# A change to a kernel

A Trainium2 kernel in raw Bass. Each change is traced through the code before it is run; then its result is given, and at the end why.

## The inputs

From the reference program:

~~~python
kernel_name = 'mk_prb_d2_jaxref_r8_964d70'
~~~

The reference program's inputs, by name, type and shape:

~~~text
L0_attn_x: float32 [4, 1024, 128]
L0_attn_W_qkv: float32 [384, 128]
L0_ffn_gate_w: float32 [8, 128]
L0_ffn_gate_b: float32 [8]
L0_ffn_up_w: float32 [8, 408, 128]
L0_ffn_up_b: float32 [8, 408]
L0_ffn_gp_w: float32 [8, 408, 128]
L0_ffn_gp_b: float32 [8, 408]
L0_ffn_down_w: float32 [8, 128, 408]
L0_ffn_down_b: float32 [8, 128]
L1_attn_basis_w: float32 [64, 128]
L1_attn_core: float32 [64, 64]
L1_attn_head_residual: float32 [16, 64, 64]
L1_attn_v_w: float32 [128, 128]
L1_attn_v_b: float32 [128]
L1_attn_o_w: float32 [128, 128]
L1_attn_o_b: float32 [128]
L1_ffn_Wg: float32 [8, 128]
L1_ffn_W1: float32 [8, 352, 128]
L1_ffn_W2: float32 [8, 128, 352]
L1_ffn_W3: float32 [8, 352, 128]
~~~

## The kernel

This version passes the check below. Parts that the changes do not touch are left out, as marked.

~~~python
from contextlib import ExitStack
import numpy as np
import concourse.bass as bass
from concourse import mybir
F32 = mybir.dt.float32
F16 = mybir.dt.float16
BF16 = mybir.dt.bfloat16
I32 = mybir.dt.int32
U32 = mybir.dt.uint32
ALU = mybir.AluOpType
ACT = mybir.ActivationFunctionType
AX = mybir.AxisListType
P = 128
D = 128
BATCH, SEQ = 4, 1024
NT = BATCH * SEQ // P
# ... lines 17 to 21 left out
NTILE = 72
NSLOT = NTILE * P
HEADS, RANK, HD = 16, 64, 8
OUT_USES = 2
HG = 4
NG = BATCH * HEADS // HG
DMA_RING = 4096
EPS = 1e-5
BIG = 1e30
# ... lines 31 to 47 stand in the diff
        def sb(name, shape, dt=F32):
            return ctx.enter_context(nc.sbuf_tensor(name, shape, dt))
        def dram(name, shape, dt=F32):
            return nc.dram_tensor(name, shape, dt).ap()
        def sem(name):
            return ctx.enter_context(nc.semaphore(name))
        PS = ctx.enter_context(nc.psum_tensor("PS", [P, 8, 512], F32))
        slots_in = [dram("slots_in0", [NSLOT, D]), dram("slots_in1", [NSLOT, D])]
        slots_out = [dram("slots_out0", [NSLOT, D]), dram("slots_out1", [NSLOT, D])]
        X = sb("X", [P, NT, D])
        XN = sb("XN", [P, NT, D])
        ident = sb("ident", [P, P])
        before = sb("before", [P, P])
# ... lines 61 to 68 left out
        tile_no = sb("tile_no", [P, NTILE])
# ... lines 70 to 72 left out
        w_top = [[sb("w_top%d_%d" % (l, c), [P, NT]) for c in range(2)] for l in range(2)]
        slot = [[sb("slot%d_%d" % (l, c), [P, NT], I32) for c in range(2)] for l in range(2)]
        expert_of = [sb("expert_of%d" % l, [P, NTILE], I32) for l in range(2)]
# ... lines 76 to 80 left out
        gat = sb("gat", [P, 4, D])
        ARENA = 30400
        arena = sb("arena", [P, ARENA])
# ... lines 84 to 93 left out
        prob = carve(2 * SEQ).rearrange("p (k c) -> p k c", k=2)
        probT = carve(2 * SEQ).rearrange("p (k c) -> p k c", k=2)
        at[0] = 12800
        RT = [carve(NT * NE).rearrange("p (n e) -> p n e", e=NE) for _ in range(6)]
        stats = RT[0].rearrange("p n e -> p (n e)")[:, 0:NT * 6].rearrange("p (n c) -> p n c", c=6)
        core = RT[1].rearrange("p n e -> p (n e)")[0:RANK, 0:2 * RANK].rearrange("p (c s) -> p c s", c=2)
        head_mean = RT[2].rearrange("p n e -> p (n e)")[0:RANK, 0:RANK]
        r_map = carve(NTILE * NE).rearrange("p (j e) -> p j e", e=NE)
        at[0] = work
        both = carve(2 * F0).rearrange("p (c f) -> p c f", c=2)
        pre = carve(2 * F0).rearrange("p (k f) -> p k f", k=2)
        hid = carve(2 * F0).rearrange("p (k f) -> p k f", k=2)
# ... lines 106 to 121 left out
        y1 = XN
        wq = sb("wq", [P, 3 * D + NE])
        gb = sb("gb", [P, NE])
        heads_fixed = sb("heads_fixed", [P, 2, HG * RANK])
        q_fixed = heads_fixed[:, 0, :].rearrange("p (k t) -> p k t", k=2)
        nmax = sb("nmax", [P, 2])
        den = sb("den", [P, 2])
        rden = sb("rden", [P, 2])
        wv1 = sb("wv1", [P, D + NE])
        basis = sb("basis", [P, P])
# ... lines 132 to 135 left out
        heads = sb("heads", [P, HEADS, RANK])
# ... lines 137 to 140 left out
        junk = gat[:].rearrange("p a b -> p (a b)").bitcast(BF16).rearrange("p (k c) -> p k c", k=2)
# ... lines 142 to 155 left out
        loaded_w1 = S("loaded_w1")
        W1_LOADS = 11
        loaded_moe = [S("loaded_moe0"), S("loaded_moe1")]
        zeroed = S("zeroed")
        names = ("stats mv var sd rstd xs_ready xn_ready xn_t xt_ready proj ev_act ev_dve route route_act "
                 "route_pe routed scattered xe_t xeT_ready up_done pre_ready hid_ready hid_t "
                 "hidT_ready dn_done ye_ready gat_used half_sum both_ready").split()
        L = [{n: S(n + str(l)) for n in names} for l in range(2)]
        for l in range(2):
            for n in ("xe_loaded", "ye_stored", "gathered"):
                L[l][n] = [S(n + "%d_%d" % (l, k)) for k in range(2)]
        q_ready, s_done, max_done, exp_done, p_t, pT_dve, pT_act, pv_done, rden_done, x_att0 = (
            S(n) for n in "q_ready s_done max_done exp_done p_t pT_dve pT_act pv_done rden_done x_att0".split())
        def moe_sp(sp, l):
            s = L[l]
            sp.wait_ge(s["scattered"], 16 * 2 * NT)
            def load(j, k):
                if not known_below(j, 2):
                    sp.wait_ge(s["xe_t"], j - 1)
                sp.dma_start(xe[:, k, :], slots_in[l][bass.ds(j * P, P), :]).then_inc(s["xe_loaded"][k], 16)
            def store(j, k):
                sp.wait_ge(s["ye_ready"], j + 1)
                sp.dma_start(slots_out[l][bass.ds(j * P, P), :], ye[:, k, :]).then_inc(s["ye_stored"][k], 16)
            def step(j, k):
                if not (isinstance(j, int) and j >= NTILE - 2):
                    load(j + 2, k)
                if not known_below(j, 2):
# ... lines 183 to 189 stand in the diff
            s = L[l]
            pool.wait_ge(s["routed"], 1)
            pool.wait_ge(s["xn_ready"], NT)
            for n in range(NT):
                for c in range(2):
                    pool.indirect_dma_start(
                        out=slots_in[l], out_offset=bass.IndirectOffsetOnAxis(ap=slot[l][c][:, n:n + 1], axis=0),
                        in_=XN[:, n, :], in_offset=None).then_inc(s["scattered"], 16)
            for k in range(2):
                pool.wait_ge(s["ye_stored"][k], 16 * (NTILE // 2))
            for n in range(NT):
                if n >= 2:
                    pool.wait_ge(s["gat_used"], n - 1)
                for c in range(2):
                    pool.indirect_dma_start(
                        out=gat[:, 2 * (n % 2) + c, :], out_offset=None, in_=slots_out[l],
                        in_offset=bass.IndirectOffsetOnAxis(ap=slot[l][c][:, n:n + 1], axis=0),
                    ).then_inc(s["gathered"][n % 2], 16)
        def proj_pe(pe, l):
            s = L[l]
# ... lines 210 to 214 left out
            def project(n, k):
                pe.wait_ge(s["xt_ready"], n + 1)
                if not known_below(n, 2):
                    pe.wait_ge(s["ev_act"], n - 1)
                    pe.wait_ge(s["ev_dve"], n - 1)
# ... lines 220 to 228 left out
            def step(n, k):
                if not (isinstance(n, int) and n == NT - 1):
# ... lines 231 to 247 stand in the diff
                    pe.wait_ge(exp_done, n - 1)
                b = sequence_of(n)
                for c in range(2):
                    mm = pe.matmul(PS[:, 2 * k + c, :], q_fixed[:, k, :], kT[:, bass.ds(b * TB + 4 * c, 4), :],
                                   start=True, stop=True)
                mm.then_inc(s_done, 1)
            def turn(n, k):
                pe.wait_ge(exp_done, n + 1)
                if not known_below(n, 1):
                    pe.wait_ge(pT_dve, n)
                    pe.wait_ge(pT_act, n)
                for c in range(TB):
                    mm = pe.transpose(PS[:, 4 + c // 4, (c % 4) * P:(c % 4 + 1) * P],
                                      prob[:, k, c * P:(c + 1) * P], ident[:])
                    if c % 4 == 3:
                        mm.then_inc(p_t, 1)
            def values(n, k):
                pe.wait_ge(pT_dve, n + 1)
                pe.wait_ge(pT_act, n + 1)
                if not known_below(n, 2):
                    pe.wait_ge(x_att0, n - 1)
                b = sequence_of(n)
                for c in range(TB):
                    mm = pe.matmul(PS[:, 6 + k, 0:D], probT[:, k, c * P:(c + 1) * P],
# ... lines 272 to 291 stand in the diff
                    pe.wait_ge(s["xeT_ready"], j)
                pe.transpose(PS[:, 4, 0:P], xe[:, k, :], ident[:]).then_inc(s["xe_t"], 1)
            def up(j, k):
# ... lines 295 to 299 left out
                e = pe.value_load(expert_of[l][0:1, bass.ds(j, 1)], min_val=0, max_val=NE - 1)
                for c in range(2):
                    mm = pe.matmul(PS[:, 2 * k + c, 0:FW], xeT[:, k, :], w_in[:, bass.ds(e, 1), c * FW:(c + 1) * FW],
# ... lines 303 to 313 left out
            def down(j, k):
                pe.wait_ge(s["hidT_ready"], j + 1)
                if not known_below(j, 2):
                    pe.wait_ge(s["ye_ready"], j - 1)
                e = pe.value_load(expert_of[l][0:1, bass.ds(j, 1)], min_val=0, max_val=NE - 1)
                for c, m in enumerate(chunks):
                    mm = pe.matmul(PS[:, 6 + k, 0:D], hidT[0:m, k, c, :], w_dn[0:m, bass.ds(e, 1), c, :],
                                   start=(c == 0), stop=(c == len(chunks) - 1))
                mm.then_inc(s["dn_done"], 1)
            def step(j, k):
                last = isinstance(j, int) and j >= NTILE - 2
                if not (last and j == NTILE - 1):
                    up(j + 1, 1 - k)
                if not last:
                    turn_in(j + 2, k)
                turn_hidden(j, k)
                if not known_below(j, 1):
                    down(j - 1, 1 - k)
# ... lines 332 to 338 stand in the diff
            act.wait_ge(s["var"], 1)
            act.activation(std[:], std[:], ACT.Sqrt).then_inc(s["sd"], 1)
        def proj_act(act, l):
            s = L[l]
# ... lines 343 to 347 left out
            def copy_kq(n, k):
                act.wait_ge(s["proj"], n + 1)
                if l == 1:
                    act.activation(lat[:, bass.ds(n * P, P)], PS[:, 2 + k, 0:P], ACT.Copy)
                    act.activation(lat_hi[:, bass.ds(n * P, P)], PS[:, 2 + k, 0:P], ACT.Copy).then_inc(s["ev_act"], 1)
                    return
                act.activation(kT[:, bass.ds(n, 1), :], PS[:, 2 + k, 0:P], ACT.Copy)
                act.activation(qT[:, bass.ds(n, 1), :], PS[:, 2 + k, P:2 * P], ACT.Copy,
                               scale=float(D) ** -0.5).then_inc(s["ev_act"], 1)
            def step(n, k):
                if not (isinstance(n, int) and n == NT - 1):
# ... lines 359 to 373 stand in the diff
                act.activation(q_fixed[:, k, :], qT[:, bass.ds(n, 1), :], ACT.Copy).then_inc(q_ready, 1)
            def exps(n, k):
                act.wait_ge(max_done, n + 1)
                if not known_below(n, 2):
                    act.wait_ge(p_t, 2 * (n - 1))
                    act.wait_ge(rden_done, n - 1)
                act.activation(prob[:, k, :], PS[:, 2 * k:2 * k + 2, :].rearrange("p a b -> p (a b)"), ACT.Exp,
                               bias=nmax[:, k:k + 1], accum_out=den[:, k:k + 1]).then_inc(exp_done, 1)
            def copy_pT(n, k):
                act.wait_ge(p_t, 2 * n + 2)
                if not known_below(n, 2):
# ... lines 385 to 400 stand in the diff
            def copy_xeT(j, k):
                act.wait_ge(s["xe_t"], j + 1)
# ... lines 403 to 405 left out
            def silu(j, k):
                if l == 1:
                    act.wait_ge(s["up_done"], j + 1)
                    if not known_below(j, 2):
                        act.wait_ge(s["hid_ready"], j - 1)
                    act.activation(pre[:, k, 0:FW], PS[:, 2 * k, 0:FW], ACT.Silu).then_inc(s["pre_ready"], 1)
                    return
                act.wait_ge(s["pre_ready"], j + 1)
                if not known_below(j, 2):
                    act.wait_ge(s["hid_t"], j - 1)
                act.activation(hid[:, k, 0:FW], pre[:, k, 0:FW], ACT.Silu).then_inc(s["hid_ready"], 1)
            def copy_hidT(j, k):
# ... lines 418 to 423 left out
                else:
                    act.activation(hidT[0:96, k, 2, :], PS[0:96, 5, 2 * P:3 * P], ACT.Copy)
                    act.activation(hidT[:, k, 0:2, :].rearrange("p a b -> p (a b)"), PS[:, 5, 0:2 * P],
# ... lines 427 to 441 stand in the diff
                ins = dve.bn_stats(stats[:, n, :], X[:, n, :])
            ins.then_inc(s["stats"], 1)
            dve.wait_ge(s["stats"], 1)
            for n in range(NT):
                ins = dve.bn_aggr(mean_var[:, n, :], stats[:, n, :])
            ins.then_inc(s["mv"], 1)
            dve.wait_ge(s["mv"], 1)
            dve.tensor_scalar(std[:], mean_var[:, :, 1], EPS, None, ALU.add).then_inc(s["var"], 1)
# ... lines 450 to 452 left out
        def proj_dve(dve, l):
            s = L[l]
            def normalise(n, k):
                if not known_below(n, 2):
                    dve.wait_ge(s["xn_t"], n - 1)
                for dst, done in ((xn_fixed[:, k, :], "xs_ready"), (XN[:, bass.ds(n, 1), :], "xn_ready")):
                    dve.tensor_scalar(dst, X[:, bass.ds(n, 1), :], mean_var[:, bass.ds(n, 1), 0],
                                      rstd[:, bass.ds(n, 1)], ALU.subtract, ALU.mult).then_inc(s[done], 1)
            def copy_v(n, k):
                dve.wait_ge(s["proj"], n + 1)
                if l == 1:
                    dve.tensor_tensor(v9[:, bass.ds(n, 1), :, 0:HD],
                                      PS[:, 4 + k, 0:D].rearrange("p (o h c) -> p o h c", o=1, h=HEADS),
                                      vb[:].rearrange("p (o h c) -> p o h c", o=1, h=HEADS), ALU.add)
                    dve.tensor_copy(lg1[:, bass.ds(n, 1), :], PS[:, 4 + k, D:D + NE].unsqueeze(1))
                    dve.wait_ge(s["ev_act"], n + 1)
                    dve.tensor_tensor(lat_lo[0:RANK, bass.ds(n * P, P)], PS[0:RANK, 2 + k, 0:P],
                                      lat_hi[0:RANK, bass.ds(n * P, P)], ALU.subtract).then_inc(s["ev_dve"], 1)
                    return
                dve.tensor_copy(v_lg[:, bass.ds(n, 1), :], PS[:, 4 + k, 0:D + NE]).then_inc(s["ev_dve"], 1)
            def step(n, k):
                if not (isinstance(n, int) and n >= NT - 2):
                    normalise(n + 2, k)
# ... lines 476 to 482 stand in the diff
            def link(ins):
                count[0] += 1
                ins.then_inc(s["route"], 1)
                dve.wait_ge(s["route"], count[0])
# ... lines 487 to 490 left out
            rel, ex, tmp, hot1, chosen, hot2 = RT
            top, first, second, e2, z, tot = r_small
            dve.wait_ge(s["ev_dve"], NT)
            dve.wait_ge(loaded_w0, 16 * 7)
            logits = v_lg[:, :, D:D + NE] if l == 0 else lg1[:]
            if l == 0:
                link(dve.tensor_tensor(tmp[:], logits, over_tiles(gb), ALU.add))
                logits = tmp[:]
            link(dve.tensor_reduce(top[:], logits, AX.X, ALU.max))
            dve.tensor_tensor(rel[:], logits, wide(top), ALU.subtract).then_inc(s["route_act"], 1)
            dve.wait_ge(s["route_act"], 2)
            link(dve.tensor_reduce(z[:], ex[:], AX.X, ALU.add))
# ... lines 503 to 509 left out
            dve.tensor_reduce(second[:], ex[:], AX.X, ALU.max).then_inc(s["route_act"], 1)
# ... lines 511 to 515 left out
            dve.tensor_tensor(chosen[:], hot1[:], hot2[:], ALU.add).then_inc(s["route_pe"], 1)
# ... lines 517 to 537 left out
            link(dve.tensor_reduce(n_tiles[:], rel[:].rearrange("p n e -> p (n e)").rearrange("p (e n) -> p e n", e=NE),
                                   AX.X, ALU.add))
            cur, nxt = n_tiles, upto
            for shift in (1, 2, 4):
                link(dve.tensor_copy(nxt[:, 0:shift], cur[:, 0:shift]))
                link(dve.tensor_tensor(nxt[:, shift:], cur[:, shift:], cur[:, 0:NE - shift], ALU.add))
# ... lines 544 to 546 left out
            link(dve.tensor_scalar(nxt[:], nxt[:], float(P), None, ALU.mult))
            link(dve.tensor_tensor(src[:], src[:], over_tiles(nxt), ALU.add))
            link(dve.tensor_tensor(r_map[:], tile_no[:].unsqueeze(2).to_broadcast([P, NTILE, NE]),
                                   ends[:].unsqueeze(1).to_broadcast([P, NTILE, NE]), ALU.is_ge))
            link(dve.tensor_reduce(r_tile[:], r_map[:], AX.X, ALU.add))
            link(dve.tensor_scalar(expert_of[l][:], r_tile[:], float(NE - 1), None, ALU.min))
            for c, hot in enumerate((hot1, hot2)):
                link(dve.tensor_tensor(rel[:], hot[:], src[:], ALU.mult))
                link(dve.tensor_reduce(tot[:], rel[:], AX.X, ALU.add))
                ins = dve.tensor_copy(slot[l][c][:], tot[:])
# ... lines 557 to 563 stand in the diff
                    dve.wait_ge(exp_done, n - 1)
                dve.tensor_reduce(nmax[:, k:k + 1], PS[:, 2 * k:2 * k + 2, :], AX.XY, ALU.max,
                                  negate=True).then_inc(max_done, 1)
            def copy_pT(n, k):
                dve.wait_ge(p_t, 2 * n + 1)
                if not known_below(n, 2):
                    dve.wait_ge(pv_done, n - 1)
                dve.tensor_copy(probT[:, k, 0:512], PS[:, 4, :]).then_inc(pT_dve, 1)
            def add(n, k):
                dve.wait_ge(exp_done, n + 1)
                dve.reciprocal(rden[:, k:k + 1], den[:, k:k + 1]).then_inc(rden_done, 1)
                dve.wait_ge(rden_done, n + 1)
                dve.wait_ge(pv_done, n + 1)
# ... lines 577 to 590 stand in the diff
            dve.wait_ge(loaded_moe[l], 16 * 4)
            def biased_product(j, k):
                if l == 1:
# ... lines 594 to 596 left out
                    dve.tensor_tensor(hid[:, k, 0:FW], pre[:, k, 0:FW], PS[:, 2 * k + 1, 0:FW],
                                      ALU.mult).then_inc(s["hid_ready"], 1)
                    return
                e = dve.value_load(expert_of[l][0:1, bass.ds(j, 1)], min_val=0, max_val=NE - 1)
# ... lines 601 to 603 left out
                dve.tensor_tensor(both[:], PS[:, 2 * k:2 * k + 2, 0:FW],
                                  b_in[:, bass.ds(e, 1), :].rearrange("p o (c f) -> p (o c) f", c=2),
                                  ALU.add).then_inc(s["both_ready"], 1)
# ... lines 607 to 609 left out
                dve.tensor_tensor(pre[:, k, :], both[:, 0, :], both[:, 1, :], ALU.mult).then_inc(s["pre_ready"], 1)
            def add_bias(j, k):
                if l == 1:
                    dve.wait_ge(s["dn_done"], j + 1)
                    if not known_below(j, 2):
                        dve.wait_ge(s["ye_stored"][k], 16 * turn_of(j))
                    dve.tensor_copy(ye[:, k, :], PS[:, 6 + k, 0:D]).then_inc(s["ye_ready"], 1)
                    return
                e = dve.value_load(expert_of[l][0:1, bass.ds(j, 1)], min_val=0, max_val=NE - 1)
                dve.wait_ge(s["dn_done"], j + 1)
                if not known_below(j, 2):
                    dve.wait_ge(s["ye_stored"][k], 16 * turn_of(j))
                dve.tensor_tensor(ye[:, k, :].unsqueeze(1), PS[:, 6 + k, 0:D].unsqueeze(1), b_dn[:, bass.ds(e, 1), :],
                                  ALU.add).then_inc(s["ye_ready"], 1)
            def step(j, k):
                if not (isinstance(j, int) and j == NTILE - 1):
                    biased_product(j + 1, 1 - k)
# ... lines 627 to 645 stand in the diff
            S(n) for n in ("x_att1 aux_full aux_free lt_hi_done lt_ready head_fixed v_ready score_done exp1_done "
                           "pv1_done oT_ready max_ready shiftT_ready shift_loaded0 shift_loaded1 y_done y_ready y_t "
# ... lines 648 to 655 left out
        def uses_before(q):
            return BEFORE + STEP_USES * q - (LT_USES if isinstance(q, int) and q == NG - 1 else 0)
        def group_of(q):
            if isinstance(q, int):
# ... lines 660 to 662 left out
        def has(q, lead):
            return not (isinstance(q, int) and q + lead > NG - 1)
        def aux_bank(parity, offset):
            return 6 + (BEFORE + STEP_USES * parity + offset) % 2
        def head_matrices_dve(dve):
            c = [0]
            def link(ins):
                c[0] += 1
                ins.then_inc(hm_ready, 1)
                dve.wait_ge(hm_ready, c[0])
            dve.memset(heads[RANK:P, :, :], 0.0)
            link(dve.tensor_reduce(head_mean[:], heads[0:RANK, :, :].rearrange("p h s -> p s h"), AX.X, ALU.add))
            link(dve.tensor_tensor(core[:, 0, :], core[:, 0, :], core[:, 1, :], ALU.add))
            link(dve.tensor_scalar(core[:, 0, :], core[:, 0, :], 0.5 / HEADS, None, ALU.mult))
            link(dve.scalar_tensor_tensor(out=core[:, 0, :], in0=head_mean[:], scalar=-1.0 / HEADS,
                                          in1=core[:, 0, :], op0=ALU.mult, op1=ALU.add))
            link(dve.tensor_tensor(heads[0:RANK, :, :], heads[0:RANK, :, :],
                                   core[:, 0, :].unsqueeze(1).to_broadcast([RANK, HEADS, RANK]), ALU.add))
        def prepare1_dve(dve):
            dve.memset(lat_lo[RANK:RANK + 2, :], 1.0).then_inc(const1, 1)
# ... lines 683 to 686 left out
        def stand_alone(eng, counter):
            eng.sem_inc(counter, 1)
        def attention1_pe(pe):
            pe.wait_ge(hm_ready, 5)
            pe.wait_ge(L[1]["ev_act"], NT)
            pe.wait_ge(L[1]["ev_dve"], NT)
            pe.wait_ge(L[1]["routed"], 1)
# ... lines 694 to 718 left out
            def scores(q, k, j, h):
                b, _ = group_of(q)
                n = q * (TB * HG) + j * HG + h
                if j == 0 and h == 0:
                    pe.wait_ge(shift_loaded[k], 16 * (turn_of(q) + 1))
                if not known_below(n, 2):
                    pe.wait_ge(exp1_done, n - 1)
                keys = bass.ds(b * SEQ + j * P, P)
                for c, width in enumerate([min(512, (TB - j) * P), (TB - j) * P - 512]):
                    if width <= 0:
                        continue
                    where = PS[:, 2 * (h % 2) + c, 0:width]
                    queries = slice(j * P + 512 * c, j * P + 512 * c + width)
                    pe.matmul(where, lat_hi[:, keys], lt_hl[:, k, h, queries], start=True, stop=False)
                    mm = pe.matmul(where, lat_lo[0:RANK + 2, keys], lt_hm[0:RANK + 2, k, h, queries],
                                   start=False, stop=(c == 1))
                    if c == 0:
                        mm = pe.matmul(where[:, 0:P], ident16[:], late16[:], start=False, stop=True)
                mm.then_inc(score_done, 1)
            def values(q, k, j):
                pe.wait_ge(exp1_done, q * (TB * HG) + (j + 1) * HG)
                if j == 0:
                    pe.wait_ge(v_ready, q + 1)
                    if not known_below(q, 1):
                        pe.wait_ge(oT_ready, q)
                for c in range(2):
                    lo, hi = max(j * P, 512 * c), 512 * (c + 1)
                    if lo >= hi:
                        continue
                    for h in range(HG):
                        v0 = (j * HG + h) * (HD + 1)
                        mm = pe.matmul(PS[32 * h:32 * h + 32, 4 + c, lo - 512 * c:hi - 512 * c],
                                       v_rows[:, k, v0:v0 + 32], prob1[j % 2][:, h, lo - j * P:hi - j * P],
                                       start=(j == 0), stop=(j == TB - 1 or (c == 0 and j == 3)),
                                       tile_position=(0, 32 * h))
                mm.then_inc(pv1_done, 1)
# ... lines 755 to 763 left out
            def step(q, k):
                u = uses_before(q)
                n = 0
                for j in range(TB):
                    for h in range(HG):
                        scores(q, k, j, h)
# ... lines 770 to 773 left out
                    if j > 0:
                        values(q, k, j - 1)
                values(q, k, TB - 1)
# ... lines 777 to 784 left out
            for q in range(2):
                latent_heads(q, q, q * LT_USES, lambda o: 6 + o % 2)
# ... lines 787 to 793 stand in the diff
            def turn(n, k):
                pe.wait_ge(y_ready, n + 1)
# ... lines 796 to 798 left out
            def product(n, k):
                pe.wait_ge(yT_ready, n + 1)
                if not known_below(n, 2):
                    pe.wait_ge(x_att1, n - 1)
                pe.matmul(PS[:, 2 + k, 0:D], yT[:, k, :], ow[:], start=True, stop=True).then_inc(o_done, 1)
            def step(n, k):
                if not (isinstance(n, int) and n == NT - 1):
# ... lines 806 to 812 stand in the diff
            act.wait_ge(L[1]["ev_dve"], NT)
            def fix_heads(q, k):
# ... lines 815 to 817 left out
                act.activation(heads_fixed[:, k, :].rearrange("p (h s) -> p h s", h=HG),
                               heads[:, bass.ds(g * HG, HG), :], ACT.Copy).then_inc(head_fixed, 1)
            def fix_values(q, k):
# ... lines 821 to 823 left out
                act.activation(v_fixed[k], v9[:, bass.ds(b * TB, TB), bass.ds(g * HG, HG), :],
                               ACT.Copy).then_inc(v_ready, 1)
            def latent_hi(q, k, u, bank):
                for pair in range(2):
                    for c in range(2):
                        o = 2 * pair + c
                        act.wait_ge(aux_full, u + o + 1)
                        for half in range(2):
                            rows = slice(64 * half, 64 * half + 64)
                            ins = act.activation(lt_hl[rows, k, 2 * pair + half, c * 512:(c + 1) * 512],
                                                 PS[rows, bank(o), :], ACT.Copy)
                        ins.then_inc(lt_hi_done, 1)
            def exps(q, k, j, h):
                n = q * (TB * HG) + j * HG + h
                act.wait_ge(score_done, n + 1)
                if h == 0 and not (isinstance(q, int) and q * TB + j < 2):
                    act.wait_ge(pv1_done, q * TB + j - 1)
                width = (TB - j) * P
                act.activation(prob1[j % 2][:, h, 0:width],
                               PS[:, 2 * (h % 2):2 * (h % 2) + 2, :].rearrange("p a b -> p (a b)")[:, 0:width],
                               ACT.Exp, scale=RANK ** -0.5).then_inc(exp1_done, 1)
            def step(q, k):
                for j in range(TB):
                    for h in range(HG):
                        exps(q, k, j, h)
# ... lines 849 to 855 left out
                    fix_values(q + 2, k)
            for q in range(2):
# ... lines 858 to 864 stand in the diff
            def fix(n, k):
                if not known_below(n, 2):
                    act.wait_ge(y_t, n - 1)
                act.activation(y_fixed[:, k, :], y1[:, bass.ds(n, 1), :], ACT.Copy).then_inc(y_ready, 1)
# ... lines 869 to 873 left out
            def step(n, k):
                if not (isinstance(n, int) and n >= NT - 2):
                    fix(n + 2, k)
# ... lines 877 to 883 stand in the diff
                for pair in range(2):
                    for c in range(2):
                        o = 2 * pair + c
                        cols = slice(c * 512, (c + 1) * 512)
                        dve.wait_ge(lt_hi_done, LT_USES * q + o + 1)
                        for half in range(2):
                            h = 2 * pair + half
                            rows, others = slice(64 * half, 64 * half + 64), slice(64 - 64 * half, 128 - 64 * half)
                            ins = dve.tensor_tensor(lt_hl[others, k, h, cols], PS[rows, bank(o), :],
                                                    lt_hl[rows, k, h, cols], ALU.subtract)
                        ins.then_inc(aux_free, 1)
                for h in range(HG):
                    rows = slice(64 * (h % 2), 64 * (h % 2) + 64)
                    ins = dve.tensor_copy(lt_hm[0:RANK, k, h, :], lt_hl[rows, k, h, :])
                ins.then_inc(lt_ready, 1)
            def block(q, k, u, bank, n):
# ... lines 900 to 903 left out
                if column < TB:
# ... lines 905 to 907 left out
                    ins = dve.tensor_tensor_reduce(junk[:, bank - 6, 0:width], PS[:, bank, 0:width], late[:, 512 - width:512],
                                                   1.0, -3e38, ALU.add, ALU.max, accum)
                else:
                    ins = dve.tensor_reduce(accum, PS[:, bank, 0:width], AX.X, ALU.max)
                ins.then_inc(aux_free, 1)
            def prepare_shift(q, k):
                dve.wait_ge(aux_free, uses_before(q - 1) + MAX_USES if not isinstance(q, int) or q > 0
# ... lines 915 to 918 left out
                dve.tensor_scalar(shift[:, k, 0, :, :], m[:, :, 0:TB], -1.0 / SHIFT, None,
                                  ALU.mult).then_inc(max_ready, 1)
                dve.wait_ge(max_ready, 3 * q + 2)
                dve.scalar_tensor_tensor(out=shift[:, k, 1, :, :], in0=shift[:, k, 0, :, :], scalar=-SHIFT,
                                         in1=m[:, :, 0:TB], op0=ALU.mult, op1=ALU.subtract).then_inc(max_ready, 1)
            def copy_shiftT(q, k, u, bank):
                dve.wait_ge(aux_full, u + 1)
                if not known_below(q, 2):
                    dve.wait_ge(shift_loaded[k], 16 * turn_of(q))
                dve.tensor_copy(shiftT[:, k, :], PS[0:2 * HG * TB, bank, 0:P // 2].bitcast(F16))\
                   .then_inc(aux_free, 1)
            def outputs(q, u, bank):
                b, g = group_of(q)
                for o in range(OUT_USES):
                    dve.wait_ge(aux_full, u + o + 1)
                    o4 = PS[:, bank(o), :].rearrange("p (i h c) -> p i h c", i=4, h=HG)
                    dve.reciprocal(rden1[:, o, :, :], o4[:, :, :, HD]).then_inc(chain1, 1)
                    dve.wait_ge(chain1, OUT_USES * q + o + 1)
                    ins = dve.tensor_tensor(
                        y1[:, bass.ds(b * TB + 4 * o, 4), bass.ds(g * HG * HD, HG * HD)]
                        .rearrange("p i (h c) -> p i h c", h=HG), o4[:, :, :, 0:HD],
                        rden1[:, o, :, :].unsqueeze(3).to_broadcast([P, 4, HG, HD]), ALU.mult)
                    ins.then_inc(aux_free, 1)
            def step(q, k):
# ... lines 943 to 956 left out
                latent_lo(q, q, q * LT_USES, lambda o: 6 + o % 2)
            for n in range(MAX_USES):
# ... lines 959 to 965 stand in the diff
                dve.wait_ge(o_done, n + 1)
                dve.tensor_tensor(o_tmp[:, k, :], PS[:, 2 + k, 0:D], ob[:], ALU.add).then_inc(y_done, 1)
# ... lines 968 to 974 stand in the diff
                stand_alone(sp, passed_sp)
# ... lines 976 to 982 stand in the diff
            sp.dma_start(X[:], a["x"].rearrange("(n p) d -> p n d", p=P)).then_inc(loaded_x, 16)
            sp.dma_start(ident[:], a["ident"]).then_inc(loaded_w0, 16)
            sp.dma_start(wq[:], a["wqkvg"]).then_inc(loaded_w0, 16)
            sp.dma_start(gb[:], a["gate_b"].partition_broadcast(P)).then_inc(loaded_w0, 16)
            sp.dma_start(before[:], a["before"]).then_inc(loaded_w0, 16)
            sp.dma_start(iota_e[:], a["iota_e"].partition_broadcast(P)).then_inc(loaded_w0, 16)
            sp.dma_start(steps128[:], a["steps128"].partition_broadcast(P)).then_inc(loaded_w0, 16)
            sp.dma_start(tile_no[:], a["tile_no"].partition_broadcast(P)).then_inc(loaded_w0, 16)
            for dst, name in ((wv1, "wv1"), (basis, "basis"), (ow, "ow"), (core, "core"), (late, "late"),
                              (late16, "late16"), (ident16, "ident16"), (identh, "identh")):
                sp.dma_start(dst[:], a[name]).then_inc(loaded_w1, 16)
            sp.dma_start(heads[0:RANK, :, :], a["heads"]).then_inc(loaded_w1, 16)
            for dst, name in ((vb, "v_b"), (ob, "o_b")):
                sp.dma_start(dst[:], a[name].partition_broadcast(P)).then_inc(loaded_w1, 16)
            sp.dma_start(w_in[:], a["w_in0"]).then_inc(loaded_moe[0], 16)
            sp.dma_start(b_in[:], a["b_in0"].partition_broadcast(P)).then_inc(loaded_moe[0], 16)
            sp.dma_start(b_dn[:], a["b_dn0"].partition_broadcast(P)).then_inc(loaded_moe[0], 16)
            sp.dma_start(w_dn[0:102, :, :, :], a["w_dn0"]).then_inc(loaded_moe[0], 16)
            moe_sp(sp, 0)
            sp.wait_ge(L[0]["ye_ready"], NTILE)
            sp.dma_start(w_in[:, :, 0:2 * F1], a["w_in1"]).then_inc(loaded_moe[1], 16)
            first = 0
            for c, m in enumerate(CH1):
                sp.dma_start(w_dn[0:m, :, c, :], a["w_dn1"][:, first:first + m, :].rearrange("e f d -> f e d"))\
                    .then_inc(loaded_moe[1], 16)
                first += m
            attention1_sp(sp)
            moe_sp(sp, 1)
            sp.wait_ge(L[1]["gat_used"], NT)
            sp.dma_start(out.rearrange("(n p) d -> p n d", p=P), X[:]).then_inc(S("stored"), 16)
            sp.wait_ge(S("stored"), 16)
        @block.gpsimd
        def _(pool):
            nc.gpsimd.memset(gat[:], 0.0).then_inc(S("zero_tile"), 1)
            pool.wait_ge(S("zero_tile"), 1)
            for l in range(2):
                pool.dma_start(slots_in[l].rearrange("(p n c) d -> p n (c d)", p=P, c=4),
                               gat[:].rearrange("p a b -> p (a b)").unsqueeze(1)
                               .to_broadcast([P, NTILE // 4, 4 * D])).then_inc(zeroed, 16)
# ... lines 1022 to 1024 left out
        @block.tensor
        def _(pe):
# ... lines 1027 to 1036 stand in the diff
            moe_pe(pe, 1)
        @block.scalar
        def _(act):
# ... lines 1040 to 1047 stand in the diff
            attention1_act(act)
            moe_act(act, 1)
# ... lines 1050 to 1072 stand in the diff
def laid_out(i):
    f32 = np.float32
# ... lines 1075 to 1087 left out
    a["core"] = np.stack([i["L1_attn_core"], i["L1_attn_core"].T], 1)
# ... lines 1089 to 1100 left out
def kernel(**inputs):
# ... lines 1102 to 1105 left out
    ins = {n[3:]: nc.dram_tensor(n, v.shape, mybir.dt.from_np(v.dtype), kind="ExternalInput").ap()
# ... lines 1107 to 1111 left out
~~~

## The check

Each version is built for the chip and then run in the instruction-level simulator with its race detector on. The run must end, and the outputs must be finite and agree with the reference within bounds. A version can fail by a data race, a semaphore race, a deadlock, NaN or inf, wrong values, a read of memory that it has not written, or a refusal by the build. The simulator fills memory that was never written with NaN and refuses most reads of bytes that still belong to an earlier tile.

## Change 1, to the kernel above

~~~diff
--- before.py
+++ after.py
@@ -31,17 +31,19 @@
 SHIFT = 16.0
 def known_below(i, bound):
     return isinstance(i, int) and i < bound
+def known(i, value):
+    return isinstance(i, int) and i == value
 def turn_of(j):
     return j // 2 if isinstance(j, int) else j >> 1
 def sequence_of(n):
     return n // TB if isinstance(n, int) else (n >> (TB.bit_length() - 1)).with_bounds(min_val=0, max_val=BATCH - 1)
-def tile_loop(eng, count, body, peel=2, tail=2):
-    for i in range(peel):
+def tile_loop(eng, start, end, body, peel=2, tail=2):
+    for i in range(start, start + peel):
         body(i, i % 2)
-    with eng.Fori(peel // 2, (count - tail) // 2) as pair:
+    with eng.Fori((start + peel) // 2, (end - tail) // 2) as pair:
         body(2 * pair, 0)
         body(2 * pair + 1, 1)
-    for i in range(count - tail, count):
+    for i in range(end - tail, end):
         body(i, i % 2)
 def two_layers(nc, a, out):
     with ExitStack() as ctx:
@@ -183,7 +185,7 @@
                     store(j - 2, k)
             load(0, 0)
             load(1, 1)
-            tile_loop(sp, NTILE, step)
+            tile_loop(sp, 0, NTILE, step)
             store(NTILE - 2, 0)
             store(NTILE - 1, 1)
         def route_pool(pool, l):
@@ -231,17 +233,20 @@
                     transpose(n + 1, 1 - k)
                 project(n, k)
             transpose(0, 0)
-            tile_loop(pe, NT, step)
+            tile_loop(pe, 0, NT, step)
         def route_pe(pe, l):
             s = L[l]
             pe.wait_ge(s["route_pe"], 1)
             chosen = RT[4][:].rearrange("p n e -> p (n e)")
             pe.matmul(PS[:, 4, 0:NT * NE], before[:], chosen, start=True, stop=True)
             pe.matmul(PS[:, 5, 0:NT * NE], ones[:], chosen, start=True, stop=True).then_inc(s["route_pe"], 1)
-        def attention0_pe(pe):
-            pe.wait_ge(L[0]["ev_act"], NT)
-            pe.wait_ge(L[0]["ev_dve"], NT)
-            pe.wait_ge(L[0]["routed"], 1)
+        def attention0_pe(pe, first, end):
+            if first == 0:
+                pe.wait_ge(L[0]["ev_act"], NT)
+                pe.wait_ge(L[0]["ev_dve"], NT)
+                pe.wait_ge(L[0]["routed"], 1)
+            else:
+                pe.wait_ge(L[0]["ye_ready"], NTILE)
             def scores(n, k):
                 pe.wait_ge(q_ready, n + 1)
                 if not known_below(n, 2):
@@ -272,20 +277,20 @@
                                    v_lg[:, bass.ds(b * TB + c, 1), 0:D], start=(c == 0), stop=(c == TB - 1))
                 mm.then_inc(pv_done, 1)
             def step(n, k):
-                if not (isinstance(n, int) and n == NT - 1):
+                if not known(n, end - 1):
                     scores(n + 1, 1 - k)
                 turn(n, k)
-                if not known_below(n, 1):
+                if not known(n, first):
                     values(n - 1, 1 - k)
-            scores(0, 0)
-            tile_loop(pe, NT, step)
-            values(NT - 1, 1)
+            scores(first, 0)
+            tile_loop(pe, first, end, step)
+            values(end - 1, 1)
         def moe_pe(pe, l):
             s = L[l]
             FW, chunks = (F0, CH0) if l == 0 else (F1, CH1)
             pe.wait_ge(loaded_moe[l], 16 * 4)
             pe.wait_ge(s["routed"], 1)
-            pe.wait_ge(x_att0 if l == 0 else x_att1, NT)
+            pe.wait_ge(x_att0, NT // 2) if l == 0 else pe.wait_ge(x_att1, NT)
             def turn_in(j, k):
                 pe.wait_ge(s["xe_loaded"][k], 16 * (turn_of(j) + 1))
                 if not known_below(j, 1):
@@ -332,7 +337,7 @@
             turn_in(0, 0)
             up(0, 0)
             turn_in(1, 1)
-            tile_loop(pe, NTILE, step)
+            tile_loop(pe, 0, NTILE, step)
             down(NTILE - 1, 1)
         def norm_act(act, l):
             s = L[l]
@@ -359,15 +364,16 @@
                     copy_xnT(n + 1, 1 - k)
                 copy_kq(n, k)
             copy_xnT(0, 0)
-            tile_loop(act, NT, step)
+            tile_loop(act, 0, NT, step)
         def route_act(act, l):
             s = L[l]
             act.wait_ge(s["route_act"], 1)
             act.activation(RT[1][:], RT[0][:], ACT.Exp).then_inc(s["route_act"], 1)
             act.wait_ge(s["route_act"], 3)
             act.activation(r_small[3][:], r_small[2][:], ACT.Exp).then_inc(s["route_act"], 1)
-        def attention0_act(act):
-            act.wait_ge(L[0]["ev_act"], NT)
+        def attention0_act(act, first, end):
+            if first == 0:
+                act.wait_ge(L[0]["ev_act"], NT)
             def copy_q(n, k):
                 if not known_below(n, 2):
                     act.wait_ge(s_done, n - 1)
@@ -385,16 +391,15 @@
                     act.wait_ge(pv_done, n - 1)
                 act.activation(probT[:, k, 512:1024], PS[:, 5, :], ACT.Copy).then_inc(pT_act, 1)
             def step(n, k):
-                last = isinstance(n, int) and n >= NT - 2
-                if not (last and n == NT - 1):
+                if not (known(n, end - 2) or known(n, end - 1)):
+                    copy_q(n + 2, k)
+                if not known(n, end - 1):
                     exps(n + 1, 1 - k)
-                if not last:
-                    copy_q(n + 2, k)
                 copy_pT(n, k)
-            copy_q(0, 0)
-            copy_q(1, 1)
-            exps(0, 0)
-            tile_loop(act, NT, step)
+            copy_q(first, 0)
+            copy_q(first + 1, 1)
+            exps(first, 0)
+            tile_loop(act, first, end, step)
         def moe_act(act, l):
             s = L[l]
             FW, chunks = (F0, CH0) if l == 0 else (F1, CH1)
@@ -427,15 +432,15 @@
                                    ACT.Copy).then_inc(s["hidT_ready"], 1)
             def step(j, k):
                 last = isinstance(j, int) and j >= NTILE - 2
-                if not (last and j == NTILE - 1):
-                    silu(j + 1, 1 - k)
                 if not last:
                     copy_xeT(j + 2, k)
                 copy_hidT(j, k)
+                if not (last and j == NTILE - 1):
+                    silu(j + 1, 1 - k)
             copy_xeT(0, 0)
             copy_xeT(1, 1)
             silu(0, 0)
-            tile_loop(act, NTILE, step)
+            tile_loop(act, 0, NTILE, step)
         def norm_dve(dve, l):
             s = L[l]
             for n in range(NT):
@@ -476,7 +481,7 @@
                 copy_v(n, k)
             normalise(0, 0)
             normalise(1, 1)
-            tile_loop(dve, NT, step)
+            tile_loop(dve, 0, NT, step)
         def route_dve(dve, l):
             s = L[l]
             count = [0]
@@ -557,7 +562,7 @@
                 if c == 0:
                     link(ins)
             ins.then_inc(s["routed"], 1)
-        def attention0_dve(dve):
+        def attention0_dve(dve, first, end):
             def maxima(n, k):
                 dve.wait_ge(s_done, n + 1)
                 if not known_below(n, 2):
@@ -577,14 +582,17 @@
                 dve.scalar_tensor_tensor(out=X[:, bass.ds(n, 1), :], in0=PS[:, 6 + k, 0:D].unsqueeze(1), scalar=rden[:, k:k + 1],
                                          in1=X[:, bass.ds(n, 1), :], op0=ALU.mult, op1=ALU.add).then_inc(x_att0, 1)
             def step(n, k):
-                if not (isinstance(n, int) and n == NT - 1):
+                if not known(n, end - 1):
                     maxima(n + 1, 1 - k)
                 copy_pT(n, k)
-                if not known_below(n, 1):
+                if not known(n, first):
                     add(n - 1, 1 - k)
-            maxima(0, 0)
-            tile_loop(dve, NT, step)
-            add(NT - 1, 1)
+                if first > 0:
+                    for c in range(NT // (end - first)):
+                        combine(dve, 0, (n - first) * (NT // (end - first)) + c, c % 2, x_att0, n)
+            maxima(first, 0)
+            tile_loop(dve, first, end, step)
+            add(end - 1, 1)
         def moe_dve(dve, l):
             s = L[l]
             FW = F0 if l == 0 else F1
@@ -627,19 +635,18 @@
                 if not known_below(j, 1):
                     add_bias(j - 1, 1 - k)
             biased_product(0, 0)
-            tile_loop(dve, NTILE, step)
+            tile_loop(dve, 0, NTILE, step)
             add_bias(NTILE - 1, 1)
-        def combine_dve(dve, l):
-            s = L[l]
-            for n in range(NT):
-                dve.wait_ge(s["gathered"][n % 2], 32 * (n // 2 + 1))
-                dve.scalar_tensor_tensor(out=X[:, n, :], in0=gat[:, 2 * (n % 2), :], scalar=w_top[l][0][:, n:n + 1],
-                                         in1=X[:, n, :], op0=ALU.mult, op1=ALU.add).then_inc(s["half_sum"], 1)
-                dve.wait_ge(s["half_sum"], n + 1)
-                ins = dve.scalar_tensor_tensor(out=X[:, n, :], in0=gat[:, 2 * (n % 2) + 1, :],
-                                               scalar=w_top[l][1][:, n:n + 1], in1=X[:, n, :],
-                                               op0=ALU.mult, op1=ALU.add)
-                ins.then_inc(s["gat_used"], 1)
+        def combine(dve, l, m, k, attended, count):
+            s = L[l]
+            one = bass.ds(m, 1)
+            dve.wait_ge(attended, count)
+            dve.wait_ge(s["gathered"][k], 32 * (turn_of(m) + 1))
+            dve.scalar_tensor_tensor(out=X[:, one, :], in0=gat[:, 2 * k:2 * k + 1, :], scalar=w_top[l][0][:, one],
+                                     in1=X[:, one, :], op0=ALU.mult, op1=ALU.add).then_inc(s["half_sum"], 1)
+            dve.wait_ge(s["half_sum"], m + 1)
+            dve.scalar_tensor_tensor(out=X[:, one, :], in0=gat[:, 2 * k + 1:2 * k + 2, :], scalar=w_top[l][1][:, one],
+                                     in1=X[:, one, :], op0=ALU.mult, op1=ALU.add).then_inc(s["gat_used"], 1)
         (x_att1, aux_full, aux_free, lt_hi_done, lt_ready, head_fixed, v_ready, score_done, exp1_done, pv1_done,
          oT_ready, max_ready, shiftT_ready, shift_loaded0, shift_loaded1, y_done, y_ready, y_t, yT_ready, o_done,
          chain1, hm_ready, const1, passed_pe, passed_dve, passed_sp) = (
@@ -787,7 +794,7 @@
             for n in range(MAX_USES):
                 block(0, 0, 2 * LT_USES + n, 6 + n % 2, n)
             turn_shift(0, 0, BEFORE - 1, 6 + (BEFORE - 1) % 2)
-            tile_loop(pe, NG, step)
+            tile_loop(pe, 0, NG, step)
             project_out_pe(pe)
         def project_out_pe(pe):
             pe.wait_ge(exp1_done, NG * TB * HG)
@@ -806,7 +813,7 @@
                     turn(n + 1, 1 - k)
                 product(n, k)
             turn(0, 0)
-            tile_loop(pe, NT, step)
+            tile_loop(pe, 0, NT, step)
         def attention1_act(act):
             act.wait_ge(hm_ready, 5)
             act.wait_ge(const1, 2)
@@ -858,7 +865,7 @@
                 fix_heads(q, q)
                 fix_values(q, q)
                 latent_hi(q, q, q * LT_USES, lambda o: 6 + o % 2)
-            tile_loop(act, NG, step)
+            tile_loop(act, 0, NG, step)
             project_out_act(act)
         def project_out_act(act):
             act.wait_ge(aux_free, uses_before(NG - 1) + OUT_USES)
@@ -877,7 +884,7 @@
                 copy_yT(n, k)
             fix(0, 0)
             fix(1, 1)
-            tile_loop(act, NT, step)
+            tile_loop(act, 0, NT, step)
         def attention1_dve(dve):
             dve.wait_ge(L[1]["scattered"], 16 * 2 * NT)
             def latent_lo(q, k, u, bank):
@@ -959,7 +966,7 @@
                 block(0, 0, 2 * LT_USES + n, 6 + n % 2, n)
             prepare_shift(0, 0)
             copy_shiftT(0, 0, BEFORE - 1, 6 + (BEFORE - 1) % 2)
-            tile_loop(dve, NG, step)
+            tile_loop(dve, 0, NG, step)
             project_out_dve(dve)
         def project_out_dve(dve):
             def step(n, k):
@@ -968,7 +975,7 @@
                 dve.wait_ge(y_done, n + 1)
                 dve.tensor_tensor(X[:, bass.ds(n, 1), :], X[:, bass.ds(n, 1), :], o_tmp[:, k, :].unsqueeze(1),
                                   ALU.add).then_inc(x_att1, 1)
-            tile_loop(dve, NT, step)
+            tile_loop(dve, 0, NT, step)
         def attention1_sp(sp):
             def step(q, k):
                 sp.wait_ge(aux_free, BEFORE if isinstance(q, int) and q == 0 else uses_before(q - 1) + MAX_USES + 1)
@@ -976,7 +983,7 @@
                 sp.wait_ge(lt_ready, q + 1)
                 sp.dma_start(lt_hm[RANK:RANK + 2, k, :, :].rearrange("r h t -> r (h t)")
                              .rearrange("r (m t) -> r m t", t=P), shiftT[:, k, :]).then_inc(shift_loaded[k], 16)
-            tile_loop(sp, NG, step)
+            tile_loop(sp, 0, NG, step)
         block = ctx.enter_context(nc.Block())
         @block.sync
         def _(sp):
@@ -1027,10 +1034,11 @@
             pe.wait_ge(loaded_w0, 16 * 7)
             proj_pe(pe, 0)
             route_pe(pe, 0)
-            attention0_pe(pe)
+            attention0_pe(pe, 0, NT // 2)
             moe_pe(pe, 0)
+            attention0_pe(pe, NT // 2, NT)
             pe.wait_ge(loaded_w1, 16 * W1_LOADS)
-            pe.wait_ge(L[0]["ye_ready"], NTILE)
+            pe.wait_ge(x_att0, NT)
             proj_pe(pe, 1)
             route_pe(pe, 1)
             attention1_pe(pe)
@@ -1040,8 +1048,9 @@
             norm_act(act, 0)
             proj_act(act, 0)
             route_act(act, 0)
-            attention0_act(act)
+            attention0_act(act, 0, NT // 2)
             moe_act(act, 0)
+            attention0_act(act, NT // 2, NT)
             norm_act(act, 1)
             proj_act(act, 1)
             route_act(act, 1)
@@ -1050,23 +1059,24 @@
         @block.vector
         def _(dve):
             dve.memset(ones[:], 1.0)
-            dve.wait_ge(loaded_w1, 16 * W1_LOADS)
-            head_matrices_dve(dve)
             dve.wait_ge(loaded_x, 16)
             norm_dve(dve, 0)
             proj_dve(dve, 0)
             route_dve(dve, 0)
-            attention0_dve(dve)
+            attention0_dve(dve, 0, NT // 2)
             moe_dve(dve, 0)
-            combine_dve(dve, 0)
+            attention0_dve(dve, NT // 2, NT)
             dve.wait_ge(L[0]["gat_used"], NT)
             norm_dve(dve, 1)
             prepare1_dve(dve)
+            dve.wait_ge(loaded_w1, 16 * W1_LOADS)
+            head_matrices_dve(dve)
             proj_dve(dve, 1)
             route_dve(dve, 1)
             attention1_dve(dve)
             moe_dve(dve, 1)
-            combine_dve(dve, 1)
+            for n in range(NT):
+                combine(dve, 1, n, n % 2, x_att1, NT)
 INPUTS = ("L0_attn_x L0_attn_W_qkv L0_ffn_gate_w L0_ffn_gate_b L0_ffn_up_w L0_ffn_up_b L0_ffn_gp_w L0_ffn_gp_b "
           "L0_ffn_down_w L0_ffn_down_b L1_attn_basis_w L1_attn_core L1_attn_head_residual L1_attn_v_w L1_attn_v_b "
           "L1_attn_o_w L1_attn_o_b L1_ffn_Wg L1_ffn_W1 L1_ffn_W2 L1_ffn_W3").split()
~~~

### Trace

1. The hunks, in order.
- `tile_loop` gains `start, end`, and `known` is new. `moe_sp`, `proj_pe` and the other loops pass 0 as the start.
- `attention0_pe/act/dve` take `first, end`. They touch q_fixed, prob, probT, banks 0-7, and q_ready, s_done, max_done, exp_done, p_t, pT_*, pv_done, rden_done, x_att0.
- `moe_pe` waits x_att0 for 16 in layer 0.
- The ACT attention step issues `copy_q` before `exps`. The ACT MoE step issues `silu` last.
- `attention0_dve` calls `combine` in its second half (X, gat, w_top, gathered, half_sum, gat_used).
- `combine` replaces `combine_dve`, with dynamic indices.
- The engine programs run attention, MoE, attention. PE waits `x_att0, NT` before projection 1. In DVE, `wait_ge(loaded_w1, ...)` and `head_matrices_dve` move from the front to after `prepare1_dve`. Layer 1 combines in a Python loop.

2. Loop bounds. First half (0,16): bodies 0, 1, then pair 1..6 gives 2..13, then 14, 15. Second half (16,32): 16, 17, then pair 9..14 gives 18..29, then 30, 31. Parity agrees with k. For (0,72): 0, 1, 2..69, 70, 71. All indices are visited once.

3. Do the semaphore counts continue over the split? `copy_q(16)` waits s_done 15 and `copy_q(17)` waits 16; the first half left 16. `exps(16)` waits max_done 17, p_t 30, rden_done 15. `turn(16)` waits exp_done 17, pT_dve 16, pT_act 16. `values(16)` waits x_att0 15. At n=20, `scores(21)` needs q_ready 22 and exp_done 20, both produced in preceding steps. At the tail, `known(n, end-1)` suppresses `scores(32)` and `values(31,1)` closes. The counts hold.

4. PSUM over the split. MoE uses 0-3 for up, 4 and 5 for transposes, 6 and 7 for down. The second half starts with `pe.wait_ge(L[0]["ye_ready"], NTILE)`: `ye_ready` 72 needs `dn_done` 72, which needs `hidT_ready` 72, so ACT and DVE have finished their reads. In the other direction `x_att0, NT // 2` follows pv_done 16, which follows pT_act and pT_dve 16. No bank conflict appears.

5. Does `copy_q(n+2)` before `exps(n+1)` block? It waits s_done n+1, which is `scores(n)`, issued one PE step earlier and needing only exp_done n-1. At n=0 it waits s_done 1 from `scores(0,0)`. It proceeds.

6. The MoE ACT order. `copy_hidT(j)` needs turn_hidden(j), which needs hid_ready for j. In layer 0 that is `silu(j)`, issued in step j-1 (or up front for 0). In layer 1 DVE made it from pre_ready j+1 in its step j-1. PE issues `up(j+1)`, `turn_in(j+2)`, `turn_hidden(j)` without needing silu(j+1), as far as the printed waits show; the waits of lines 295-299 and 303-313 are left out. No printed cycle.

7. `combine` in the second half. Step 16 takes m = 0, 1 with x_att0 16; step 20 takes m = 8, 9 with 20; step 31 takes m = 30, 31 with 31. `k = c` matches the parity of m, and `gathered[k]` waits 32*(m//2+1). X[31] is combined before `add(31)`. The two updates are additions, so the value is unharmed. Is `add(31)` ordered after that write? Its reciprocal is issued behind the combine and `wait_ge(rden_done, 32)` follows, on a strict FIFO engine, so it is ordered. Shapes [P,1,D] with a [P,1] scalar agree.

8. Does layer 1's norm see `add(31)`? After `add(end - 1, 1)` comes `dve.wait_ge(L[0]["gat_used"], NT)`, already reached by the combine of m = 31, which was issued before that add. `bn_stats(stats[:, 31, :], X[:, 31, :])` then reads X[31] with no wait on x_att0 32 in DVE. The Trainium skill's Vector engine page says the DRAIN does not make a same-engine read after write safe; it also says one intervening operation removes the stale read, and 31 stand here. On hardware it would likely be right, but no semaphore orders the pair, so a race detector may report it.

9. Who writes the bytes of the moved `head_matrices_dve`? It reads `heads` and `core`. `heads` is its own tensor. `core` is not: `core = RT[1].rearrange(...)[0:RANK, 0:2 * RANK]`, and `head_mean = RT[2]...`. RT[1] holds 32*8 = 256 floats per partition, of which `core` takes the first 128 on 64 partitions. The SP queue fills it at kernel start with `sp.dma_start(dst[:], a[name]).then_inc(loaded_w1, 16)`.

10. Who else writes RT[1] in layer 0? `route_act` does: `act.activation(RT[1][:], RT[0][:], ACT.Exp)`. On DVE `rel, ex, tmp, hot1, chosen, hot2 = RT` names it `ex`. Before the change, DVE waited loaded_w1 for 176 and finished the head matrices ahead of everything; `route_act` came after through route_act 1. So the DMA and the last read of `core` preceded the Exp.

11. What orders them now? DVE reaches routing after loaded_x, the norm, ev_dve 32 and `loaded_w0, 16 * 7`. PE has waited loaded_w0. ACT's visible route wait is route_act 1. The first remaining printed waits on loaded_w1 are PE's before `proj_pe(pe, 1)` and DVE's after `prepare1_dve`. The loaded_moe waits also come after routing. Therefore the DMA write of `core` and the Exp write of RT[1] on partitions 0-63 have nothing ordering them. So do DVE's reads of `ex` against that DMA.

12. If the DMA lands first, the Exp overwrites `core`, and `link(dve.tensor_tensor(core[:, 0, :], core[:, 0, :], core[:, 1, :], ALU.add))` later reads whatever that storage holds by then, possibly prob data if the arena ranges meet. The layer 1 head matrices are then wrong. If it lands later, routing numbers are damaged. Neither order gives a correct kernel.

13. Arena survival of kT, qT and v_lg through MoE 0 depends on lines 84-93 and 106-121, left out; it is not decided here. It would act later than step 11.

14. Weighing. The lost loaded_w1 ordering before routing is met first, in layer 0, on every schedule. The X[31] pair of step 8 comes later and points the same way. Wrong values from the clobbered `core` would be the outcome only if the detector stayed silent. The forecast is a data race between the DMA into `core` and the routing accesses of RT[1].

Verdict before the run: it fails with a data race (chance of passing: 4 in 100).

### Result

The version failed with a data race.

~~~text
RaceCondition: Single-core race (core 0)
WRITE(arena) without proper synchronization with prior op WRITE(arena) that updates loaded_w1 to 64, but this WRITE only waited on loaded_w1 >= 0. The prior op is SDMA packets on HWDGE queue of SP (qSPDynamicHW) engines 0,1,2,3,4,5,6,7,8,9,10,11,12,13,14,15 (#11 on engine 0).
Prior Instruction I-63 :  SP DMACopy out=[dt.float32@arena_set+13056:[[30400, 64], [1, 128]]] in=[dt.float32@in_core_set:[[128, 64], [1, 128]]] queue=qSPDynamicHW mode=Copy oob_is_err=True cce_op=AluOpType.bypass single_packet=False ant_dge_precooked=False  update:S[loaded_w1]+=16
Current Instruction I-5711 : ACT Activation wait:S[route_act0]>=1 out=[dt.float32@arena_set+13056:[[30400, 128], [1, 256]]] in=[dt.float32@arena_set+12800:[[30400, 128], [1, 256]], 0, 1, 0] func=ActivationFunctionType.Exp  update:S[route_act0]++1
~~~

## Trying a fix

Steps 9 to 11 found it: I-63, the fourth w1 load (4 * 16 = 64), fills core at arena 13056 = 12800 + 256, RT[1]; I-5711 is route_act's Exp. Restoring the front wait and head matrices orders both and consumes core before routing. Step 8 also needs x_att0.

~~~diff
--- before.py
+++ after.py
@@ -1060,4 +1060,6 @@
         def _(dve):
             dve.memset(ones[:], 1.0)
+            dve.wait_ge(loaded_w1, 16 * W1_LOADS)
+            head_matrices_dve(dve)
             dve.wait_ge(loaded_x, 16)
             norm_dve(dve, 0)
@@ -1068,8 +1070,7 @@
             attention0_dve(dve, NT // 2, NT)
             dve.wait_ge(L[0]["gat_used"], NT)
+            dve.wait_ge(x_att0, NT)
             norm_dve(dve, 1)
             prepare1_dve(dve)
-            dve.wait_ge(loaded_w1, 16 * W1_LOADS)
-            head_matrices_dve(dve)
             proj_dve(dve, 1)
             route_dve(dve, 1)
~~~

DVE again sees all 11 loads and finishes with core before route_act 1 releases the Exp. The added wait orders add(31) before bn_stats; x_att0 reaches exactly 32, so neither wait can hang. No space is added and the split stays. The remaining risk is a fault hidden so far: an arena overlap between the second attention half and the MoE tensors, whose carving is left out in part. Chance of passing: 80 in 100.

The patched version passed the check.

The pass confirms that the restored wait and head matrices cure the race on the simulator; the patched version was not run on a chip. The patch gives up the later placement: DVE again waits for all 11 loads before layer 0. Moving `core` and `head_mean` out of `RT`, for example into half 1 of `heads_fixed`, would be another place to mend. Whether `x_att0` was needed for the check is not proven: no run tested it alone.

## Why change 1 failed

The message gives the rule: a write that comes later in the program to bytes that a DMA fills must be ordered after that DMA's completion, and the Exp's path counted no `loaded_w1`. DVE's early wait for 16 × 11 = 176, ahead of `route_act`, supplied that order before.

A chip would be harmed (not run): with the DMA landed first, the Exp overwrites `core`, and layer 1's heads are built from whatever that storage holds by then.

The trace in hindsight. The forecast before the run was right, by the right cause. Steps 9 to 11 decided it.

Step 12 is false where it says "If it lands later, routing numbers are damaged". A landing after the last routing read of `RT[1]` leaves routing intact. Whether `core` then survives depends on arena lines left out.

Step 5 says that `scores(n)` needs "only exp_done n-1". It also waits for `q_ready` n+1, from `copy_q(n)`, which ACT issued before `copy_q(n+2)`, so the step's conclusion stands.

Step 8's second suspicion, X[31] read with no wait on `x_att0`, is answered in the patched version by `dve.wait_ge(x_att0, NT)`. Whether the checker would have reported that pair was not run.

Steps 6 and 13 rested on left-out lines. The patched version keeps those orders and placements, so its pass settles them in the simulator only.

To carry over. When a wait and the consumer of a preloaded buffer move later in a kernel, look up which storage the buffer aliases, and check every write to that storage between the load and the new place of use.
